# Two of eight adjacency units per non-dual visit multiplied whole in fp32, with statistic tiles rebuilt on GpSimd and ScalarE, a new Pool/Vector split, and output stores moved to the scalar queue

A Trainium2 kernel in raw Bass, reviewed for correctness before it was run.

## The reference

~~~python
import numpy as np
import jax
import jax.numpy as jnp
def _softmax(x, axis=-1):
    return jax.nn.softmax(x, axis=axis)
def _gelu(x):
    return jax.nn.gelu(x, approximate=True)
def _silu(x):
    return jax.nn.silu(x)
def _sigmoid(x):
    return jax.nn.sigmoid(x)
def _layernorm(x, axis=-1, eps=1e-05):
    m = jnp.mean(x, axis=axis, keepdims=True)
    v = jnp.var(x, axis=axis, keepdims=True)
    return (x - m) / jnp.sqrt(v + eps)
def _scatter_add(tgt, idx, src, axis=0):
    return tgt.at[idx].add(src)
def _segment_sum(src, seg, n):
    return jax.ops.segment_sum(src, seg, n)
kernel_name = 'mk_adj_preln_d2_adj_r2_d396db'
def setup_inputs(seed: int=0):
    np.random.seed(seed)
    _w = jnp.asarray
    def _rec_inputs():
        import jax
        import jax.numpy as jnp
        _gk = jax.random.key(seed)
        x = -0.000929 + 1 * jax.random.normal(jax.random.fold_in(_gk, 1), (4096, 128), jnp.float32)
        _a = jax.random.bernoulli(jax.random.fold_in(_gk, 2), 0.00195312, (4096, 4096))
        _a = jnp.logical_or(_a, jnp.swapaxes(_a, -1, -2))
        _a = jnp.logical_or(_a, jnp.eye(4096, dtype=bool))
        _af = _a.astype(jnp.float32)
        _af = _af * jax.random.uniform(jax.random.fold_in(_gk, 3), (4096, 4096), jnp.float32, 0.05, 1)
        adj = _af
        return (x, adj)
    x, adj = _rec_inputs()
    def _L0_gnn_setup():
        import jax, jax.numpy as jnp
        import numpy as np
        N = 4096
        D = 128
        def _xavier(key, shape):
            fan_in, fan_out = shape
            limit = float(np.sqrt(6.0 / (fan_in + fan_out)))
            return jax.random.uniform(key, shape, jnp.float32, -limit, limit)
        key = jax.random.key(seed)
        kH, kA, k1, k2, k3, k4 = jax.random.split(key, 6)
        return {'H': jax.random.normal(kH, (N, D), jnp.float32), 'adj': jax.random.uniform(kA, (N, N), jnp.float32), 'W_l': _xavier(k1, (D, D)), 'W_r': _xavier(k2, (D, D)), 'W_h': _xavier(k3, (D, D)), 'W_g': _xavier(k4, (D, D)), 'gamma': jnp.zeros((1,), jnp.float32)}
    _L0_gnn_all = _L0_gnn_setup()
    _L0_gnn_in = {k: v for k, v in _L0_gnn_all.items() if k in ('W_l', 'W_r', 'W_h', 'W_g', 'gamma')}
    del _L0_gnn_all
    def _L1_gnn_setup():
        import jax, jax.numpy as jnp
        import numpy as np
        IN_F, OUT_F = (128, 128)
        R, LEV, N = (2, 2, 4096)
        JD = (R - 1) * LEV + 1
        key = jax.random.key(seed)
        ks = jax.random.split(key, 7)
        x = jax.random.normal(ks[0], (N, IN_F), dtype=jnp.float32)
        d_list = jax.random.uniform(ks[1], (JD, N), dtype=jnp.float32)
        U = jax.random.normal(ks[2], (N, N), dtype=jnp.float32)
        Vt = jax.random.normal(ks[3], (N, N), dtype=jnp.float32)
        bound = float(np.sqrt(6.0 / (IN_F + OUT_F)))
        weight = jax.random.uniform(ks[4], (IN_F, OUT_F), dtype=jnp.float32, minval=-bound, maxval=bound)
        filt = jax.random.uniform(ks[5], (JD, N), dtype=jnp.float32, minval=0.9, maxval=1.1)
        bias = jnp.zeros((OUT_F,), dtype=jnp.float32)
        return {'x': x, 'd_list': d_list, 'U': U, 'Vt': Vt, 'weight': weight, 'filt': filt, 'bias': bias}
    _L1_gnn_all = _L1_gnn_setup()
    _L1_gnn_in = {k: v for k, v in _L1_gnn_all.items() if k in ('d_list', 'weight', 'filt', 'bias')}
    del _L1_gnn_all
    return {'x': x, 'adj': adj, 'L0_gnn_W_l': _L0_gnn_in['W_l'], 'L0_gnn_W_r': _L0_gnn_in['W_r'], 'L0_gnn_W_h': _L0_gnn_in['W_h'], 'L0_gnn_W_g': _L0_gnn_in['W_g'], 'L0_gnn_gamma': _L0_gnn_in['gamma'], 'L1_gnn_d_list': _L1_gnn_in['d_list'], 'L1_gnn_weight': _L1_gnn_in['weight'], 'L1_gnn_filt': _L1_gnn_in['filt'], 'L1_gnn_bias': _L1_gnn_in['bias']}
def reference(x, adj, L0_gnn_W_l, L0_gnn_W_r, L0_gnn_W_h, L0_gnn_W_g, L0_gnn_gamma, L1_gnn_d_list, L1_gnn_weight, L1_gnn_filt, L1_gnn_bias):
    import jax
    import jax.numpy as jnp
    def _L0_gnn_ref(H, adj, W_l, W_r, W_h, W_g, gamma):
        import jax, jax.numpy as jnp
        import numpy as np
        N = 4096
        D = 128
        def _xavier(key, shape):
            fan_in, fan_out = shape
            limit = float(np.sqrt(6.0 / (fan_in + fan_out)))
            return jax.random.uniform(key, shape, jnp.float32, -limit, limit)
        H_l = H @ W_l
        H_r = H @ W_r
        S = H_l @ H_r.T
        beta = jax.nn.softmax(S, axis=-1)
        B = beta @ H
        O = B @ W_h @ W_g
        return adj @ H + gamma * O
    def _L1_gnn_ref(x, d_list, U, Vt, weight, filt, bias):
        import jax, jax.numpy as jnp
        import numpy as np
        IN_F, OUT_F = (128, 128)
        R, LEV, N = (2, 2, 4096)
        JD = (R - 1) * LEV + 1
        xw = x @ weight
        Vxw = Vt @ xw
        scale = jnp.sum(d_list * filt * d_list, axis=0)
        out = U @ (scale[:, None] * Vxw)
        return out + bias
    h = jnp.maximum(_layernorm(x, axis=-1), 0.0)
    x = x + _L0_gnn_ref(h, adj, L0_gnn_W_l, L0_gnn_W_r, L0_gnn_W_h, L0_gnn_W_g, L0_gnn_gamma)
    h = jnp.maximum(_layernorm(x, axis=-1), 0.0)
    x = x + _L1_gnn_ref(h, L1_gnn_d_list, adj, adj, L1_gnn_weight, L1_gnn_filt, L1_gnn_bias)
    return x
_drawn_inputs = setup_inputs
def setup_inputs(seed=0):
    import zlib
    import numpy as np
    out = dict(_drawn_inputs(seed))
    spreads = {'L1_gnn_bias': (0.0, 0.1)}
    factors = {}
    for name, (base, spread) in spreads.items():
        noise = np.random.default_rng([zlib.crc32(name.encode()), seed]).standard_normal(out[name].shape)
        drawn = base * np.exp(spread * noise) if base else spread * noise
        out[name] = jnp.asarray(drawn.astype(out[name].dtype))
    for name, factor in factors.items():
        out[name] = (out[name] * factor).astype(out[name].dtype)
    return out
~~~

## The kernel before

This version passed the check below.

Parts that the change does not touch are left out, as marked.

~~~python
import concourse.bass as bass
from concourse import mybir
from contextlib import ExitStack
def preln_attention_graph_kernel(nc, x, adj, w_l, w_r, w_h, w_g, gamma, d_list, weight, filt, bias, out):
    f32, f32r = mybir.dt.float32, mybir.dt.float32r
    ALU, ACT, AX = mybir.AluOpType, mybir.ActivationFunctionType, mybir.AxisListType
    N, D = x.shape
    P = 128
    SQ = 32
    NQ = P // SQ
    TILES = N // P
    HALF = N // 2
    SEG = HALF // NQ
    HT = TILES // 2
    EPS = 1e-5
    ROWS = 512
    BLOCKS = ROWS // SQ
    CT = ROWS // P
    GC = HALF // ROWS
    UT = 2
    UNITS = HT // UT
    UE = UT * ROWS
    LU = 4
    LOADS = UNITS // LU
    NT, NH, NL = 4, 8, 4
    LOAD_INC = 16 * NQ
    POOL_E = 704
    RT = 4
    RG = HT // RT
    GROUPS = ((0, (0, 1), False),
              (1, (1, 0), True),
              (1, (1,), False),
              (0, (0, 1), True),
              (1, (1, 0), False),
              (0, (0,), False))
    FIRST_VISIT = [GC * sum(len(x[1]) for x in GROUPS[:g]) for g in range(len(GROUPS))]
    QR = 256
    QCH = N // QR
    QT = QR // P
    SG = 1024
    SUNITS = QT * (N // SG)
    PK = 2
    PUNITS = TILES // PK
    NPT = 4
    ctx = ExitStack()
    with ctx:
        def sb(name, shape, dt=f32):
            return ctx.enter_context(nc.sbuf_tensor(name, shape, dt))
        def sem(name):
            return ctx.enter_context(nc.semaphore(name))
        stat_hi = sb("stat_hi", [P, TILES, D], f32r)
        stat_lo = sb("stat_lo", [P, TILES, D], f32r)
        keys = sb("keys", [P, 2 * N], f32r)
        resid = sb("resid", [P, TILES, D])
# ... lines 55 to 66 left out
        LE = LU * UE
# ... lines 68 to 82 left out
        g_lo = sb("g_lo", [P, D], f32r)
        bias_sb = sb("bias_sb", [P, CT, D])
        gamma_sb = sb("gamma_sb", [P, 1])
        scale = sb("scale", [P, TILES])
# ... lines 87 to 90 left out
        nmax = sb("nmax", [P, 2, QT])
        rsum = sb("rsum", [P, 2, QT])
        coef = sb("coef", [P, 2, QT])
        uT = sb("uT", [P, ROWS])
        bt_half, btT = uT[:, 0:QR], uT[:, QR:2 * QR]
        hn = sb("hn", [P, CT, D])
        zrow = hn
        h2T = sb("h2T", [P, ROWS])
        outb = sb("outb", [P, CT, D])
        bank = [ctx.enter_context(nc.psum_tensor(f"bank{i}", [P, 2 * 512], f32)) for i in range(4)]
        sco_ps = [bank[0], bank[1]]
        pT_ps = [bank[2][:, 0:512], bank[2][:, 512:1024], bank[3][:, 512:1024]]
        pv_ps = bank[3][:, 0:512]
        q_ps = bank[3][:, 512:512 + QR]
        one = [bank[i // 2][:, 512 * (i % 2):512 * (i % 2) + 512] for i in range(8)]
        acc_ps, dual_ps = bank[0], bank[1]
        row_ps, h2_ps, xw_ps = one[4], one[5], one[6]
        st_ps = [one[7], one[6]]
        x_in = sem("x_in"); resid_in = sem("resid_in"); w_in = sem("w_in")
        ident_set = sem("ident_set"); ident_ok = sem("ident_ok")
        dve_step = sem("dve_step")
        stats_ok = sem("stats_ok"); norm_ok = sem("norm_ok"); srow_ok = sem("srow_ok"); products_ok = sem("products_ok")
        key_hi_ok = sem("key_hi_ok")
        pe_setup = sem("pe_setup")
        var_ok = sem("var_ok"); std_ok = sem("std_ok")
        h_ok = sem("h_ok"); hT_ps = sem("hT_ps"); keyT_done = sem("keyT_done"); stat_done = sem("stat_done")
        q_raw = sem("q_raw"); q_split = sem("q_split"); qh_ok = sem("qh_ok")
        sco_raw = sem("sco_raw"); sco_out = sem("sco_out"); max_ok = sem("max_ok"); exp_ok = sem("exp_ok")
        pT_raw = sem("pT_raw"); pT_hi_ok = sem("pT_hi_ok"); pT_ok = sem("pT_ok"); pv_unit = sem("pv_unit")
        bt_half_ok = sem("bt_half_ok"); bt_ok = sem("bt_ok"); att_raw = sem("att_raw"); att_ok = sem("att_ok")
        adj_loaded = [sem(f"adj_loaded{i}") for i in range(LOADS)]
        adj_turned = sem("adj_turned"); hi_ok = sem("hi_ok"); lo_dve = sem("lo_dve"); lo_pool = sem("lo_pool")
        unit_done = sem("unit_done")
        acc_out = sem("acc_out"); dual_out = sem("dual_out"); rows_raw = sem("rows_raw"); rows_ok = sem("rows_ok")
        var2_ok = sem("var2_ok"); std2_ok = sem("std2_ok"); hn_ok = sem("hn_ok")
        h2_raw = sem("h2_raw"); h2T_ok = sem("h2T_ok"); xw_raw = sem("xw_raw"); xw_out = sem("xw_out")
        y_ok = sem("y_ok"); part_raw = sem("part_raw"); part_ok = sem("part_ok")
        st_raw = sem("st_raw"); z_ok = sem("z_ok"); st_hi = sem("st_hi"); st_lo = sem("st_lo")
        out_ready = sem("out_ready"); stored = sem("stored")
        from_one = {"scalar": (acc_out, dual_out, h2T_ok, xw_out), "vector": (rows_ok, y_ok, part_ok, out_ready),
                    "tensor": (rows_raw, h2_raw, part_raw, xw_raw), "sync": (stored,)}
        def start_counts(eng, name):
            for s in from_one[name]:
                eng.sem_inc(s, 1)
        def wait(eng, s, value):
            if isinstance(value, int) and value <= 0:
                return
            eng.wait_ge(s, value + 1 if any(s is x for xs_ in from_one.values() for x in xs_) else value)
        def passes(eng, chunk, flush):
            last = None
            for g in range(len(GROUPS)):
                chunk(g, 0, last)
                with eng.Fori(1, GC) as k:
                    chunk(g, k, (g, k - 1))
                last = (g, GC - 1)
            flush(last)
        def visit_number(g, k, j):
            return FIRST_VISIT[g] + len(GROUPS[g][1]) * k + j
        def ahead(before, plan, u):
            for pos, step in plan:
                if pos == u:
                    step()
        def at(c, size):
            return slice(c, c + size) if isinstance(c, int) else bass.ds(c, size)
        def stacked(t2d, b):
            return t2d[:, P * b:P * (b + 1)]
        def key_columns(kT, g):
            v = kT.rearrange("p (h q b s) -> p h b q s", h=2, q=NQ, s=SQ)
            return v[:, g // (HT // 4), 4 * (g % (HT // 4)):4 * (g % (HT // 4)) + 4]
        def stacked_rows(yh, q):
            return yh.rearrange("p (b q s) -> p q b s", q=NQ, s=SQ)[:, at(q, 1)].rearrange("p q b s -> p (q b) s")
        def tile_of(t3d, t):
            return t3d[:, t, :] if isinstance(t, int) else t3d[:, bass.ds(t, 1), :].rearrange("p a d -> p (a d)")
        W_LOADS = 5 + 1 + CT + 2 * 2 * NQ
        block = ctx.enter_context(nc.Block())
        @block.sync
        def _(sp):
            start_counts(sp, "sync")
            xq = x.rearrange("(h q b s) d -> h q s b d", h=2, q=NQ, s=SQ)
            for h in range(2):
                for q in range(NQ):
                    sp.dma_start(xs[SQ * q:SQ * (q + 1), HT * h:HT * (h + 1), :], xq[h, q]).then_inc(x_in, 16)
            for t, w in ((wl_sb, w_l), (wr_sb, w_r), (wh_sb, w_h), (wg_sb, w_g), (w1_sb[:, :], weight)):
                sp.dma_start(t, w[:, :]).then_inc(w_in, 16)
            sp.dma_start(gamma_sb[:, :], gamma[None, :].to_broadcast([P, 1])).then_inc(w_in, 16)
            for t in range(CT):
                sp.dma_start(bias_sb[:, t, :], bias[None, :].to_broadcast([P, D])).then_inc(w_in, 16)
            for t, w in ((dl, d_list), (fl, filt)):
                for h in range(2):
                    for q in range(NQ):
                        sp.dma_start(t[HT * h:HT * (h + 1), :, SQ * q:SQ * (q + 1)],
                                     w.rearrange("j (h q b s) -> h q b j s", h=2, q=NQ, s=SQ)[h, q]).then_inc(w_in, 16)
            sp.dma_start(resid[:, :, :], x.rearrange("(t p) d -> p t d", p=P)).then_inc(resid_in, 16)
            av = adj.rearrange("(c a r) (h q l w) -> q h c l r a w", a=BLOCKS, r=SQ, h=2, q=NQ, l=LOADS)
            ov = out.rearrange("(c t p) d -> c p t d", t=CT, p=P)
            def load(g, k, j, l, rows):
                cols = GROUPS[g][1]
                v = visit_number(g, k, j)
                if isinstance(v, int) and v == 0:
                    sp.wait_ge(pT_raw, PUNITS * (QCH - 1 + l))
                else:
                    wait(sp, adj_turned, UNITS * v + LU * l - (LOADS - 1) * LU)
                dst = adj_in[l].rearrange("p (a w) -> p a w", a=BLOCKS)
                for q in reversed(range(NQ)):
                    src = av[q, cols[j], at(rows, 1), l]
                    sp.dma_start(dst[SQ * q:SQ * (q + 1)], src.rearrange("c r a w -> (c r) a w"))\
                      .then_inc(adj_loaded[l], 16)
            def store(g, k):
                n = GC * (g - 4) + k
                wait(sp, out_ready, n + 1)
                sp.dma_start(ov[at(GC * GROUPS[g][0] + k, 1)].rearrange("c p t d -> (c p) t d"), outb[:, :, :])\
                  .then_inc(stored, 16)
            def chunk(g, k, after):
                rows = GC * GROUPS[g][0] + k
                if not isinstance(k, int):
                    rows = sp.snap(rows)
                for j in range(len(GROUPS[g][1])):
                    for l in range(LOADS):
                        load(g, k, j, l, rows)
                if after and after[0] >= 4:
                    store(*after)
            passes(sp, chunk, lambda after: store(*after))
            wait(sp, stored, 16 * 2 * GC)
        @block.gpsimd
        def _(pool):
            nc.gpsimd.memset(eps_sb[:, :], EPS).then_inc(ident_ok, 1)
            nc.gpsimd.memset(ident[:, :], 0.0).then_inc(ident_set, 1)
            pool.wait_ge(ident_set, 1)
            nc.gpsimd.affine_select(out=ident[:, :], in_=ident[:, :], compare_op=ALU.not_equal, fill=1.0,
                                    base=0, pattern=[[-1, P]], channel_multiplier=1).then_inc(ident_ok, 1)
            def chunk(g, k, after):
                for j in range(len(GROUPS[g][1])):
                    for u in range(UNITS):
                        n = UNITS * visit_number(g, k, j) + u
                        wait(pool, hi_ok, n + 1)
                        wait(pool, unit_done, n - NL + 1)
                        nc.gpsimd.tensor_tensor(adj_lo[u % NL][:, 0:POOL_E], turned[u % NT][:, 0:POOL_E],
                                                adj_hi[u % NH][:, 0:POOL_E].bitcast(f32), ALU.subtract)\
                          .then_inc(lo_pool, 1)
            passes(pool, chunk, lambda after: None)
        @block.vector
        def _(dve):
            start_counts(dve, "vector")
            count = [0]
            def link(ins):
                count[0] = count[0] + 1
                ins.then_inc(dve_step, 1)
                dve.wait_ge(dve_step, count[0])
            def mean_and_var(t0, t1):
                m = [mom[:, i, t0:t1] for i in range(6)]
                s = stats[:, t0:t1, :]
                link(nc.vector.tensor_tensor(m[0], s[:, :, 1], s[:, :, 4], ALU.add))
                link(nc.vector.tensor_tensor(m[1], s[:, :, 1], s[:, :, 4], ALU.subtract))
                link(nc.vector.tensor_tensor(m[3], s[:, :, 2], s[:, :, 5], ALU.add))
                link(nc.vector.tensor_scalar(m[2], m[0], 0.5, None, ALU.mult))
                link(nc.vector.scalar_tensor_tensor(m[4], m[1], 0.25, m[1], ALU.mult, ALU.mult))
                return nc.vector.scalar_tensor_tensor(m[5], m[3], 1.0 / D, m[4], ALU.mult, ALU.add)
            dve.wait_ge(x_in, 16 * 2 * NQ)
            with dve.Fori(0, TILES - 3, 4) as t0:
                for t in range(4):
                    nc.vector.bn_stats(tile_of(stats, t0 + t), tile_of(xs, t0 + t)).then_inc(stats_ok, 1)
            dve.wait_ge(stats_ok, TILES)
            mean_and_var(0, TILES).then_inc(var_ok, 1)
            dve.wait_ge(std_ok, 1)
            link(nc.vector.reciprocal(mom[:, 1, :], mom[:, 0, :]))
            with dve.Fori(0, TILES - 3, 4) as t0:
                for t in range(4):
                    nc.vector.tensor_scalar(tile_of(xs, t0 + t), tile_of(xs, t0 + t), mom[:, 2, at(t0 + t, 1)],
                                            mom[:, 1, at(t0 + t, 1)], ALU.subtract, ALU.mult).then_inc(norm_ok, 1)
            dve.wait_ge(norm_ok, TILES)
            G = TILES // 4
            for g in range(4):
                h = xs[:, G * g:G * (g + 1), :]
                nc.vector.tensor_scalar(h, h, 0.0, None, ALU.max).then_inc(h_ok, 1)
            for g in range(4):
                dve.wait_ge(stat_done, g + 1)
# ... lines 267 to 272 left out
            link(nc.vector.tensor_tensor(srow, fl[:, 0, :], fl[:, 1, :], ALU.add))
            nc.vector.tensor_tensor(srow, srow, fl[:, 2, :], ALU.add).then_inc(srow_ok, 1)
            dve.wait_ge(pe_setup, 1)
            nc.vector.tensor_copy(wT[:, :, :], one[0][:, 0:3 * D].rearrange("p (a d) -> p a d", a=3))\
# ... lines 277 to 282 left out
            for g in range(TILES // 4):
# ... lines 284 to 286 left out
                ps = one[2 + g % 2].rearrange("p (b q s) -> p b q s", b=4, q=NQ)
                nc.vector.tensor_tensor(lo, ps, hi.bitcast(f32), ALU.subtract).then_inc(keyT_done, 1)
            dve.wait_ge(resid_in, 16)
            def q_part(c):
                wait(dve, qh_ok, c + 1)
                nc.vector.tensor_tensor(q_lo, q_ps, q_hi.bitcast(f32), ALU.subtract).then_inc(q_split, 1)
            def score_part(c, h):
                wait(dve, pT_raw, PUNITS * (c - 1))
                for u in range(SUNITS):
                    wait(dve, sco_raw, SUNITS * c + u + 1)
# ... lines 297 to 306 left out
            def prob_part(c):
                for u in range(PUNITS):
# ... lines 309 to 311 left out
                    nc.vector.tensor_tensor(s[:, :, 1, :], pT_ps[u % 3].rearrange("p (k r) -> p k r", k=PK),
                                            s[:, :, 0, :].bitcast(f32), ALU.subtract).then_inc(pT_ok, 1)
                wait(dve, bt_half_ok, c + 1)
                nc.vector.tensor_tensor(btT, pv_ps[:, 0:QR], bt_half, ALU.add).then_inc(bt_ok, 1)
            def att_part(c, h, base):
                wait(dve, exp_ok, c + 1)
# ... lines 318 to 338 left out
            with dve.Fori(1, QCH - 4, 2) as c:
                step(c, 1)
                step(c + 1, 0)
            c = QCH - 3
            step(c, 1)
            score_part(c + 2, 1)
            att_part(c, 1, base0 + 2 * c)
            prob_part(c + 1)
            att_part(c + 1, 0, base0 + 2 * (c + 1))
            prob_part(c + 2)
            att_part(c + 2, 1, base0 + 2 * (c + 2))
            dve.wait_ge(att_ok, QCH)
            def turn(v, u):
                n = UNITS * v + u
                l = u // LU
                if u % LU == 0:
                    wait(dve, adj_loaded[l], LOAD_INC * (v + 1))
                wait(dve, hi_ok, n - NT + 1)
                wait(dve, lo_pool, n - NT + 1)
                src = adj_in[l].rearrange("p (a b s) -> p b a s", a=BLOCKS, s=SQ)[:, UT * (u % LU):UT * (u % LU) + UT]
                dst = turned[u % NT].rearrange("p (b a s) -> p b a s", b=UT, s=SQ)
                nc.vector.transpose(dst, src).then_inc(adj_turned, 1)
            def low(v, u):
                n = UNITS * v + u
                wait(dve, hi_ok, n + 1)
                wait(dve, unit_done, n - NL + 1)
                nc.vector.tensor_tensor(adj_lo[u % NL][:, POOL_E:], turned[u % NT][:, POOL_E:],
                                        adj_hi[u % NH][:, POOL_E:].bitcast(f32), ALU.subtract).then_inc(lo_dve, 1)
            LN_LINKS = 1 + 5 + 1
            base_rows = count[0]
            def rows_first(c):
                count[0] = base_rows + LN_LINKS * c
                wait(dve, rows_raw, c + 1)
                r = resid[:, at(CT * c, CT), :]
                wait(dve, h2_raw, c)
                nc.vector.tensor_tensor(hn[:, :, :], row_ps.rearrange("p (t d) -> p t d", t=CT), r, ALU.add)\
                  .then_inc(rows_ok, 1)
                wait(dve, rows_ok, c + 1)
                for t in range(CT):
                    nc.vector.bn_stats(stats[:, t, :], hn[:, t, :])
                link(nc.vector.tensor_tensor(r, hn[:, :, :], bias_sb[:, :, :], ALU.add))
                mean_and_var(0, CT).then_inc(var2_ok, 1)
            def rows_second(c):
                count[0] = base_rows + LN_LINKS * c + 6
# ... lines 383 to 388 left out
            def add_y(k):
                wait(dve, acc_out, 2 * GC + k + 1)
                y = stacked_rows(yT, k)
                nc.vector.tensor_tensor(y, uT[:, :].rearrange("p (b s) -> p b s", s=SQ), y, ALU.add).then_inc(y_ok, 1)
            def add_part(k):
                wait(dve, part_raw, k + 1)
                r = resid[:, at(CT * k, CT), :]
                nc.vector.tensor_tensor(r, h2_ps.rearrange("p (t d) -> p t d", t=CT), r, ALU.add).then_inc(part_ok, 1)
            def rows_out(g, k):
                n = GC * (g - 4) + k
                wait(dve, rows_raw, 2 * GC + n + 1)
                wait(dve, stored, 16 * n)
                nc.vector.tensor_tensor(outb[:, :, :], row_ps.rearrange("p (t d) -> p t d", t=CT),
                                        resid[:, at(CT * (GC * GROUPS[g][0] + k), CT), :], ALU.add).then_inc(out_ready, 1)
            def restack(g, i):
                m = RG * g + i
                ps = st_ps[i % 2].rearrange("p (t d) -> p t d", t=RT)
                t0 = HT * GROUPS[g][0] + RT * i
                if g < 2:
                    dve.wait_ge(st_hi, m + 1)
                    nc.vector.tensor_tensor(xw_lo[:, t0:t0 + RT, :], ps, xw_hi[:, t0:t0 + RT, :].bitcast(f32),
                                            ALU.subtract).then_inc(st_lo, 1)
                else:
                    dve.wait_ge(st_raw, m + 1)
                    dve.wait_ge(st_lo, m)
                    for t in range(RT):
                        last = nc.vector.tensor_scalar(zrow[:, t, :], ps[:, t, :], scale[:, t0 + t:t0 + t + 1], None,
                                                       ALU.mult)
                    last.then_inc(z_ok, 1)
                    dve.wait_ge(st_hi, m + 1)
                    nc.vector.tensor_tensor(stat_lo[:, t0:t0 + RT, :], zrow[:, :, :],
                                            stat_hi[:, t0:t0 + RT, :].bitcast(f32), ALU.subtract).then_inc(st_lo, 1)
            def plan_of(after, g):
                if not after:
                    return []
# ... lines 424 to 433 left out
                else:
                    plan = [(6, lambda: rows_out(a, k))]
                if a < g and a < 4:
                    start, by = {0: (8, 1), 1: (3, 0), 2: (5, 1), 3: (6, 1)}[a]
                    plan += [(start + by * i, lambda i=i: restack(a, i)) for i in range(RG)]
                return plan
            turn(0, 0)
            def chunk(g, k, after):
                plan = plan_of(after, g)
                for j in range(len(GROUPS[g][1])):
                    v = visit_number(g, k, j)
                    for u in range(UNITS):
                        ahead(after, plan, UNITS * j + u)
                        if u < UNITS - 1:
                            turn(v, u + 1)
                        elif not (g == len(GROUPS) - 1 and isinstance(k, int) and k == GC - 1):
                            turn(v + 1, 0)
                        low(v, u)
            def flush(after):
                rows_out(*after)
            last = None
            for g in range(len(GROUPS)):
                chunk(g, 0, last)
                end = GC if g < len(GROUPS) - 1 else GC - 1
                with dve.Fori(1, end) as k:
                    chunk(g, k, (g, k - 1))
                if end < GC:
                    chunk(g, GC - 1, (g, GC - 2))
                last = (g, GC - 1)
            flush(last)
        @block.scalar
        def _(act):
# ... lines 466 to 469 left out
            G = TILES // 4
            for g in range(4):
                act.wait_ge(h_ok, g + 1)
                nc.scalar.activation(stat_hi[:, G * g:G * (g + 1), :], xs[:, G * g:G * (g + 1), :],
                                     ACT.Copy).then_inc(stat_done, 1)
            for g in range(TILES // 4):
                act.wait_ge(hT_ps, g + 1)
                hi = key_columns(keyT_hi, g)
                ps = one[2 + g % 2].rearrange("p (b q s) -> p b q s", b=4, q=NQ)
                nc.scalar.activation(hi, ps, ACT.Copy).then_inc(key_hi_ok, 1)
            def q_part(c):
                wait(act, q_raw, c + 1)
                wait(act, sco_raw, SUNITS * c)
                nc.scalar.activation(q_hi, q_ps, ACT.Copy).then_inc(qh_ok, 1)
            def exp_part(c, h):
                wait(act, max_ok, c + 1)
# ... lines 486 to 489 left out
            def prob_part(c):
                for u in range(PUNITS):
                    n = PUNITS * c + u
                    wait(act, pT_raw, n + 1)
                    wait(act, pv_unit, n - NPT + 1)
                    nc.scalar.activation(probT[:, u % NPT][:, :, 0, :],
                                         pT_ps[u % 3].rearrange("p (k r) -> p k r", k=PK), ACT.Copy)\
                      .then_inc(pT_hi_ok, 1)
                wait(act, pv_unit, PUNITS * (c + 1))
                nc.scalar.activation(bt_half, pv_ps[:, QR:2 * QR], ACT.Copy).then_inc(bt_half_ok, 1)
            q_part(0)
            q_part(1)
# ... lines 502 to 513 left out
            prob_part(QCH - 1)
            def take(g, k):
                o = GC * g + k
                wait(act, unit_done, UNITS * (visit_number(g, k, len(GROUPS[g][1]) - 1) + 1))
                src = acc_ps[:, at(512 * (k % 2), 512)]
                if g == 3:
                    wait(act, st_raw, RG * 3)
                    nc.scalar.activation(stacked_rows(yT, k), src.rearrange("p (b s) -> p b s", s=SQ), ACT.Copy)\
                      .then_inc(acc_out, 1)
# ... lines 523 to 525 left out
                elif g == 2:
                    wait(act, rows_raw, 2 * GC)
                    wait(act, y_ok, k)
                else:
                    wait(act, y_ok, GC)
                    wait(act, rows_raw, 2 * GC + GC * (g - 4) + k)
                nc.scalar.activation(uT[:, :], src, ACT.Copy).then_inc(acc_out, 1)
            def take_dual(g, k):
                src = dual_ps[:, at(512 * (k % 2), 512)]
                if g == 1:
                    dst, src = stacked_rows(yT, k), src.rearrange("p (b s) -> p b s", s=SQ)
                else:
                    dst = h2T[:, :]
                    wait(act, xw_raw, 2 * GC)
                    wait(act, part_raw, k)
                wait(act, unit_done, UNITS * (visit_number(g, k, len(GROUPS[g][1]) - 1) + 1))
                nc.scalar.activation(dst, src, ACT.Copy).then_inc(dual_out, 1)
            def std2(c):
                wait(act, var2_ok, c + 1)
                nc.scalar.activation(mom[:, 0, 0:CT], mom[:, 5, 0:CT], ACT.Sqrt, bias=eps_sb[:, 0:1]).then_inc(std2_ok, 1)
            def relu_out(c):
                wait(act, h2_raw, c + 1)
                wait(act, xw_raw, c)
                nc.scalar.activation(h2T[:, :], h2_ps, ACT.Relu).then_inc(h2T_ok, 1)
            def take_xw(g, k):
                wait(act, xw_raw, GC * g + k + 1)
                if g == 1:
                    wait(act, st_raw, RG)
                nc.scalar.activation(stacked_rows(xwT, k), xw_ps.rearrange("p (b s) -> p b s", s=SQ), ACT.Copy)\
                  .then_inc(xw_out, 1)
            def restack(g, i):
                m = RG * g + i
                t0 = HT * GROUPS[g][0] + RT * i
                if g < 2:
                    act.wait_ge(st_raw, m + 1)
                    nc.scalar.activation(xw_hi[:, t0:t0 + RT, :], st_ps[i % 2].rearrange("p (t d) -> p t d", t=RT),
                                         ACT.Copy).then_inc(st_hi, 1)
                else:
                    act.wait_ge(z_ok, m - 2 * RG + 1)
                    nc.scalar.activation(stat_hi[:, t0:t0 + RT, :], zrow[:, :, :], ACT.Copy).then_inc(st_hi, 1)
            def plan_of(after, g):
                if not after:
                    return []
                a, k = after
                c = GC * a + k
                if a < 2:
                    at_take, at_std, at_relu, at_xw = ({1: (2, 4, 6, 7), 2: (3, 3, 3, 3)}.get(g) if a < g
                                                       else (3, 7, 11, 13))
                    plan = [(at_take, lambda: take(a, k))]
                    if a == 1:
                        plan += [(at_take, lambda: take_dual(a, k))]
                    plan += [(at_std, lambda: std2(c)), (at_relu, lambda: relu_out(c)), (at_xw, lambda: take_xw(a, k))]
                elif a == 2:
                    plan = [(3, lambda: take(a, k))]
                elif a == 3:
                    plan = [(3, lambda: take(a, k)), (3, lambda: take_dual(a, k))]
                else:
                    plan = [(3, lambda: take(a, k))]
                if a < g and a < 4:
                    start, by = {0: (8, 1), 1: (3, 0), 2: (6, 1), 3: (7, 1)}[a]
                    plan += [(start + by * i, lambda i=i: restack(a, i)) for i in range(RG)]
                return plan
            def chunk(g, k, after):
                plan = plan_of(after, g)
                for j in range(len(GROUPS[g][1])):
                    for u in range(UNITS):
                        ahead(after, plan, UNITS * j + u)
                        n = UNITS * visit_number(g, k, j) + u
                        wait(act, adj_turned, n + 1)
                        wait(act, unit_done, n - NH + 1)
                        nc.scalar.activation(adj_hi[u % NH], turned[u % NT], ACT.Copy).then_inc(hi_ok, 1)
            passes(act, chunk, lambda after: take(*after))
        @block.tensor
        def _(pe):
            start_counts(pe, "tensor")
            mm, tr = nc.tensor.matmul, nc.tensor.transpose
            pe.wait_ge(ident_ok, 2)
            pe.wait_ge(w_in, 16 * W_LOADS)
            for i, w in enumerate((wl_sb, wr_sb, wh_sb)):
                last = tr(one[0][:, D * i:D * (i + 1)], w, ident[:, :])
            last.then_inc(pe_setup, 1)
# ... lines 607 to 618 left out
            def queries(c):
                wait(pe, q_split, c)
                wait(pe, pT_ok, PUNITS * (c - 2))
                k_hi, k_lo = keyT_hi[:, at(QR * c, QR)], keyT_lo[:, at(QR * c, QR)]
                mm(q_ps, g_hi[:, :], k_hi, start=True, stop=False)
                mm(q_ps, g_hi[:, :], k_lo, start=False, stop=False)
                mm(q_ps, g_lo[:, :], k_hi, start=False, stop=True).then_inc(q_raw, 1)
            def score_part(c):
                wait(pe, q_split, c + 1)
# ... lines 628 to 637 left out
            def prob_turn(c, h, u):
                n = PUNITS * c + u
                wait(pe, pT_ok, n - 2 if u >= 3 else PUNITS * c)
                if u == 2:
                    wait(pe, q_split, c + 3 if not isinstance(c, int) or c + 3 <= QCH else QCH)
                for k in range(PK):
                    for t in range(QT):
                        last = tr(pT_ps[u % 3][:, QR * k + P * t:QR * k + P * (t + 1)],
                                  stacked(scores[:, h, t, :], PK * u + k), ident[:, :])
                last.then_inc(pT_raw, 1)
            def prob_use(c, u):
                wait(pe, pT_ok, PUNITS * c + u + 1)
                for k in range(PK):
                    b = PK * u + k
# ... lines 652 to 683 left out
            def step(c, h):
# ... lines 685 to 687 left out
                prob_part(c, h)
            with pe.Fori(1, QCH - 4, 2) as c:
                step(c, 1)
                step(c + 1, 0)
            c = QCH - 3
            step(c, 1)
            score_part(c + 2)
            att_rows(c)
            prob_part(c + 1, 0)
            att_rows(c + 1)
            prob_part(c + 2, 1)
            att_rows(c + 2)
            stats_of = ((stat_hi, stat_lo), (stat_hi, stat_lo), (xw_hi, xw_lo), (xw_hi, xw_lo),
                        (stat_hi, stat_lo), (stat_hi, stat_lo))
            dual_stats_of = {1: (xw_hi, xw_lo), 3: (stat_hi, stat_lo)}
            def unit(g, k, j, u, acc, dual):
                n = UNITS * visit_number(g, k, j) + u
                cols = GROUPS[g][1]
                wait(pe, lo_pool, n + 1)
                wait(pe, lo_dve, n + 1)
                if isinstance(k, int) and k == 0 and g in (1, 3, 4) and j == 1:
                    wait(pe, st_lo, RG * {1: 0, 3: 2, 4: 3}[g] + UT * u // RT + 1)
                for b in range(UT):
                    t = HT * cols[j] + UT * u + b
                    hi, lo = adj_hi[u % NH][:, ROWS * b:ROWS * (b + 1)], adj_lo[u % NL][:, ROWS * b:ROWS * (b + 1)]
                    begin, end = u == 0 and b == 0, u == UNITS - 1 and b == UT - 1
                    if dual is not None:
                        s_hi, s_lo = dual_stats_of[g]
                        mm(dual, s_hi[:, t, :], hi, start=begin, stop=False)
                        mm(dual, s_hi[:, t, :], lo, start=False, stop=False)
                        mm(dual, s_lo[:, t, :], hi, start=False, stop=end)
                    s_hi, s_lo = stats_of[g]
                    mm(acc, s_hi[:, t, :], hi, start=begin and j == 0, stop=False)
                    mm(acc, s_hi[:, t, :], lo, start=False, stop=False)
                    last = mm(acc, s_lo[:, t, :], hi, start=False, stop=end and j == len(cols) - 1)
                last.then_inc(unit_done, 1)
            def sum_rows(g, k):
                wait(pe, acc_out, GC * g + k + 1)
                if g < 2:
                    wait(pe, rows_ok, GC * g + k)
                else:
                    wait(pe, out_ready, GC * (g - 4) + k)
                for t in range(CT):
                    last = tr(row_ps[:, P * t:P * (t + 1)], uT[:, P * t:P * (t + 1)], ident[:, :])
# ... lines 732 to 744 left out
            def times_weight(c):
                wait(pe, h2T_ok, c + 1)
                wait(pe, xw_out, c)
                mm(xw_ps, w1_sb[:, :], h2T[:, :], start=True, stop=True).then_inc(xw_raw, 1)
            def restack(g, i):
                m = RG * g + i
                if i == 0:
# ... lines 752 to 755 left out
                    else:
                        wait(pe, acc_out, 4 * GC)
                wait(pe, st_lo, m - 1)
                for t in range(RT):
                    last = tr(st_ps[i % 2][:, P * t:P * (t + 1)], stacked(xwT if g < 2 else yT, RT * i + t), ident[:, :])
                last.then_inc(st_raw, 1)
            def plan_of(after, g):
                if not after:
                    return []
# ... lines 765 to 775 left out
                if a < g and a < 4:
                    start, by = {0: (7, 1), 1: (0, 0), 2: (4, 1), 3: (5, 1)}[a]
                    plan += [(start + by * i, lambda i=i: restack(a, i)) for i in range(RG)]
                    if a == 1:
                        plan += [(0, lambda: pe.wait_ge(st_lo, 2 * RG))]
                return plan
            def chunk(g, k, after):
                plan = plan_of(after, g)
                acc = acc_ps[:, at(512 * (k % 2), 512)]
# ... lines 785 to 794 left out
_INS = ['x', 'adj', 'L0_gnn_W_l', 'L0_gnn_W_r', 'L0_gnn_W_h', 'L0_gnn_W_g', 'L0_gnn_gamma', 'L1_gnn_d_list',
        'L1_gnn_weight', 'L1_gnn_filt', 'L1_gnn_bias']
_OUTS = [((4096, 128), 'float32')]
def kernel(**inputs):
# ... lines 799 to 804 left out
    for name in _INS:
        a = _np.ascontiguousarray(inputs[name])
        arrays[f"in_{name}_dram"] = a
        args.append(nc.dram_tensor(f"in_{name}_dram", a.shape, _mybir.dt.from_np(a.dtype), kind="ExternalInput").ap())
    for i, (shape, dtype) in enumerate(_OUTS):
        dt = _mybir.dt.from_np(_np.dtype(dtype))
        args.append(nc.dram_tensor(f"out_{i}_dram", shape, dt, kind="ExternalOutput").ap())
# ... lines 812 to 815 left out
~~~

## The change

For units 1 and 5 of every visit without a dual product, the kernel skips the hi/lo split of the transposed adjacency and runs one fp32 matmul on `turned` in place of three f32r matmuls. This takes work off ScalarE, VectorE and GpSimd. The matching fp32 statistic tiles are made once per half in buffers idle at that time (`yT`, `xwT`, `outb`, `bias_sb`), by `add_whole` on GpSimd or by extra copies in ScalarE's `restack`. The counters `hi_ok`, `lo_pool` and `lo_dve` keep their unit numbering because the unit after a whole one adds 2. Stores move from the sync queue to ScalarE's queue.

~~~diff
--- before.py
+++ after.py
@@ -24,16 +24,19 @@
     LOADS = UNITS // LU
     NT, NH, NL = 4, 8, 4
     LOAD_INC = 16 * NQ
     POOL_E = 704
+    POOL_E_SINGLE = 832
+    WHOLE = (1, 5)
     RT = 4
     RG = HT // RT
     GROUPS = ((0, (0, 1), False),
               (1, (1, 0), True),
               (1, (1,), False),
               (0, (0, 1), True),
               (1, (1, 0), False),
               (0, (0,), False))
+    DUAL = [[x[2] and j == len(x[1]) - 1 for j in range(len(x[1]))] for x in GROUPS]
     FIRST_VISIT = [GC * sum(len(x[1]) for x in GROUPS[:g]) for g in range(len(GROUPS))]
     QR = 256
     QCH = N // QR
     QT = QR // P
@@ -96,8 +99,13 @@
         hn = sb("hn", [P, CT, D])
         zrow = hn
         h2T = sb("h2T", [P, ROWS])
         outb = sb("outb", [P, CT, D])
+        WT = UT * len(WHOLE)
+        xwT_tiles, yT_tiles = (t[:, 0:WT * D].rearrange("p (t d) -> p t d", d=D) for t in (xwT, yT))
+        h_whole = [yT_tiles, outb]
+        xw_whole = [xwT_tiles, outb]
+        z_whole = [xwT_tiles, bias_sb]
         bank = [ctx.enter_context(nc.psum_tensor(f"bank{i}", [P, 2 * 512], f32)) for i in range(4)]
         sco_ps = [bank[0], bank[1]]
         pT_ps = [bank[2][:, 0:512], bank[2][:, 512:1024], bank[3][:, 512:1024]]
         pv_ps = bank[3][:, 0:512]
@@ -124,8 +132,9 @@
         acc_out = sem("acc_out"); dual_out = sem("dual_out"); rows_raw = sem("rows_raw"); rows_ok = sem("rows_ok")
         var2_ok = sem("var2_ok"); std2_ok = sem("std2_ok"); hn_ok = sem("hn_ok")
         h2_raw = sem("h2_raw"); h2T_ok = sem("h2T_ok"); xw_raw = sem("xw_raw"); xw_out = sem("xw_out")
         y_ok = sem("y_ok"); part_raw = sem("part_raw"); part_ok = sem("part_ok")
+        whole_ok = sem("whole_ok")
         st_raw = sem("st_raw"); z_ok = sem("z_ok"); st_hi = sem("st_hi"); st_lo = sem("st_lo")
         out_ready = sem("out_ready"); stored = sem("stored")
         from_one = {"scalar": (acc_out, dual_out, h2T_ok, xw_out), "vector": (rows_ok, y_ok, part_ok, out_ready),
                     "tensor": (rows_raw, h2_raw, part_raw, xw_raw), "sync": (stored,)}
@@ -145,8 +154,12 @@
                 last = (g, GC - 1)
             flush(last)
         def visit_number(g, k, j):
             return FIRST_VISIT[g] + len(GROUPS[g][1]) * k + j
+        def is_whole(g, j, u):
+            return u in WHOLE and not DUAL[g][j]
+        def split_count(g, j, u):
+            return 2 if u and is_whole(g, j, u - 1) else 1
         def ahead(before, plan, u):
             for pos, step in plan:
                 if pos == u:
                     step()
@@ -181,9 +194,8 @@
                         sp.dma_start(t[HT * h:HT * (h + 1), :, SQ * q:SQ * (q + 1)],
                                      w.rearrange("j (h q b s) -> h q b j s", h=2, q=NQ, s=SQ)[h, q]).then_inc(w_in, 16)
             sp.dma_start(resid[:, :, :], x.rearrange("(t p) d -> p t d", p=P)).then_inc(resid_in, 16)
             av = adj.rearrange("(c a r) (h q l w) -> q h c l r a w", a=BLOCKS, r=SQ, h=2, q=NQ, l=LOADS)
-            ov = out.rearrange("(c t p) d -> c p t d", t=CT, p=P)
             def load(g, k, j, l, rows):
                 cols = GROUPS[g][1]
                 v = visit_number(g, k, j)
                 if isinstance(v, int) and v == 0:
@@ -194,40 +206,47 @@
                 for q in reversed(range(NQ)):
                     src = av[q, cols[j], at(rows, 1), l]
                     sp.dma_start(dst[SQ * q:SQ * (q + 1)], src.rearrange("c r a w -> (c r) a w"))\
                       .then_inc(adj_loaded[l], 16)
-            def store(g, k):
-                n = GC * (g - 4) + k
-                wait(sp, out_ready, n + 1)
-                sp.dma_start(ov[at(GC * GROUPS[g][0] + k, 1)].rearrange("c p t d -> (c p) t d"), outb[:, :, :])\
-                  .then_inc(stored, 16)
             def chunk(g, k, after):
                 rows = GC * GROUPS[g][0] + k
                 if not isinstance(k, int):
                     rows = sp.snap(rows)
                 for j in range(len(GROUPS[g][1])):
                     for l in range(LOADS):
                         load(g, k, j, l, rows)
-                if after and after[0] >= 4:
-                    store(*after)
-            passes(sp, chunk, lambda after: store(*after))
+            passes(sp, chunk, lambda after: None)
             wait(sp, stored, 16 * 2 * GC)
         @block.gpsimd
         def _(pool):
             nc.gpsimd.memset(eps_sb[:, :], EPS).then_inc(ident_ok, 1)
             nc.gpsimd.memset(ident[:, :], 0.0).then_inc(ident_set, 1)
             pool.wait_ge(ident_set, 1)
             nc.gpsimd.affine_select(out=ident[:, :], in_=ident[:, :], compare_op=ALU.not_equal, fill=1.0,
                                     base=0, pattern=[[-1, P]], channel_multiplier=1).then_inc(ident_ok, 1)
+            def add_whole(dst, hi, lo, half):
+                for w, u in enumerate(WHOLE):
+                    t = HT * half + UT * u
+                    nc.gpsimd.tensor_tensor(dst[half][:, UT * w:UT * (w + 1), :], hi[:, t:t + UT, :].bitcast(f32),
+                                            lo[:, t:t + UT, :].bitcast(f32), ALU.add).then_inc(whole_ok, 1)
+            add_whole(h_whole, stat_hi, stat_lo, 1)
+            pool.wait_ge(pT_raw, PUNITS * QCH)
+            add_whole(h_whole, stat_hi, stat_lo, 0)
             def chunk(g, k, after):
                 for j in range(len(GROUPS[g][1])):
+                    e = POOL_E if DUAL[g][j] else POOL_E_SINGLE
                     for u in range(UNITS):
+                        if g == 2 and isinstance(k, int) and u == UNITS - 1:
+                            pool.wait_ge(st_lo, 2 * RG)
+                            add_whole(xw_whole, xw_hi, xw_lo, 0)
+                        if is_whole(g, j, u):
+                            continue
                         n = UNITS * visit_number(g, k, j) + u
                         wait(pool, hi_ok, n + 1)
                         wait(pool, unit_done, n - NL + 1)
-                        nc.gpsimd.tensor_tensor(adj_lo[u % NL][:, 0:POOL_E], turned[u % NT][:, 0:POOL_E],
-                                                adj_hi[u % NH][:, 0:POOL_E].bitcast(f32), ALU.subtract)\
-                          .then_inc(lo_pool, 1)
+                        nc.gpsimd.tensor_tensor(adj_lo[u % NL][:, 0:e], turned[u % NT][:, 0:e],
+                                                adj_hi[u % NH][:, 0:e].bitcast(f32), ALU.subtract)\
+                          .then_inc(lo_pool, split_count(g, j, u))
             passes(pool, chunk, lambda after: None)
         @block.vector
         def _(dve):
             start_counts(dve, "vector")
@@ -352,19 +371,24 @@
                 n = UNITS * v + u
                 l = u // LU
                 if u % LU == 0:
                     wait(dve, adj_loaded[l], LOAD_INC * (v + 1))
-                wait(dve, hi_ok, n - NT + 1)
-                wait(dve, lo_pool, n - NT + 1)
+                if u in WHOLE:
+                    wait(dve, unit_done, n - NT + 1)
+                else:
+                    wait(dve, hi_ok, n - NT + 1)
+                    wait(dve, lo_pool, n - NT + 1)
                 src = adj_in[l].rearrange("p (a b s) -> p b a s", a=BLOCKS, s=SQ)[:, UT * (u % LU):UT * (u % LU) + UT]
                 dst = turned[u % NT].rearrange("p (b a s) -> p b a s", b=UT, s=SQ)
                 nc.vector.transpose(dst, src).then_inc(adj_turned, 1)
-            def low(v, u):
+            def low(g, j, v, u):
                 n = UNITS * v + u
+                e = POOL_E if DUAL[g][j] else POOL_E_SINGLE
                 wait(dve, hi_ok, n + 1)
                 wait(dve, unit_done, n - NL + 1)
-                nc.vector.tensor_tensor(adj_lo[u % NL][:, POOL_E:], turned[u % NT][:, POOL_E:],
-                                        adj_hi[u % NH][:, POOL_E:].bitcast(f32), ALU.subtract).then_inc(lo_dve, 1)
+                nc.vector.tensor_tensor(adj_lo[u % NL][:, e:], turned[u % NT][:, e:],
+                                        adj_hi[u % NH][:, e:].bitcast(f32), ALU.subtract)\
+                  .then_inc(lo_dve, split_count(g, j, u))
             LN_LINKS = 1 + 5 + 1
             base_rows = count[0]
             def rows_first(c):
                 count[0] = base_rows + LN_LINKS * c
@@ -447,9 +471,10 @@
                         if u < UNITS - 1:
                             turn(v, u + 1)
                         elif not (g == len(GROUPS) - 1 and isinstance(k, int) and k == GC - 1):
                             turn(v + 1, 0)
-                        low(v, u)
+                        if not is_whole(g, j, u):
+                            low(g, j, v, u)
             def flush(after):
                 rows_out(*after)
             last = None
             for g in range(len(GROUPS)):
@@ -539,8 +564,13 @@
                     wait(act, xw_raw, 2 * GC)
                     wait(act, part_raw, k)
                 wait(act, unit_done, UNITS * (visit_number(g, k, len(GROUPS[g][1]) - 1) + 1))
                 nc.scalar.activation(dst, src, ACT.Copy).then_inc(dual_out, 1)
+            ov = out.rearrange("(c t p) d -> c p t d", t=CT, p=P)
+            def store(g, k):
+                wait(act, out_ready, GC * (g - 4) + k + 1)
+                nc.scalar.dma_start(ov[at(GC * GROUPS[g][0] + k, 1)].rearrange("c p t d -> (c p) t d"),
+                                    outb[:, :, :]).then_inc(stored, 16)
             def std2(c):
                 wait(act, var2_ok, c + 1)
                 nc.scalar.activation(mom[:, 0, 0:CT], mom[:, 5, 0:CT], ACT.Sqrt, bias=eps_sb[:, 0:1]).then_inc(std2_ok, 1)
             def relu_out(c):
@@ -554,15 +584,24 @@
                 nc.scalar.activation(stacked_rows(xwT, k), xw_ps.rearrange("p (b s) -> p b s", s=SQ), ACT.Copy)\
                   .then_inc(xw_out, 1)
             def restack(g, i):
                 m = RG * g + i
-                t0 = HT * GROUPS[g][0] + RT * i
+                half = GROUPS[g][0]
+                t0 = HT * half + RT * i
+                rows = st_ps[i % 2].rearrange("p (t d) -> p t d", t=RT) if g < 2 else zrow
                 if g < 2:
                     act.wait_ge(st_raw, m + 1)
+                else:
+                    act.wait_ge(z_ok, m - 2 * RG + 1)
+                for w, u in enumerate(WHOLE):
+                    if UT * u // RT == i and g > 0:
+                        t = UT * u - RT * i
+                        nc.scalar.activation((xw_whole if g < 2 else z_whole)[half][:, UT * w:UT * (w + 1), :],
+                                             rows[:, t:t + UT, :], ACT.Copy)
+                if g < 2:
                     nc.scalar.activation(xw_hi[:, t0:t0 + RT, :], st_ps[i % 2].rearrange("p (t d) -> p t d", t=RT),
                                          ACT.Copy).then_inc(st_hi, 1)
                 else:
-                    act.wait_ge(z_ok, m - 2 * RG + 1)
                     nc.scalar.activation(stat_hi[:, t0:t0 + RT, :], zrow[:, :, :], ACT.Copy).then_inc(st_hi, 1)
             def plan_of(after, g):
                 if not after:
                     return []
@@ -579,9 +618,9 @@
                     plan = [(3, lambda: take(a, k))]
                 elif a == 3:
                     plan = [(3, lambda: take(a, k)), (3, lambda: take_dual(a, k))]
                 else:
-                    plan = [(3, lambda: take(a, k))]
+                    plan = [(3, lambda: take(a, k)), (7, lambda: store(a, k))]
                 if a < g and a < 4:
                     start, by = {0: (8, 1), 1: (3, 0), 2: (6, 1), 3: (7, 1)}[a]
                     plan += [(start + by * i, lambda i=i: restack(a, i)) for i in range(RG)]
                 return plan
@@ -589,13 +628,19 @@
                 plan = plan_of(after, g)
                 for j in range(len(GROUPS[g][1])):
                     for u in range(UNITS):
                         ahead(after, plan, UNITS * j + u)
+                        if is_whole(g, j, u):
+                            continue
                         n = UNITS * visit_number(g, k, j) + u
                         wait(act, adj_turned, n + 1)
                         wait(act, unit_done, n - NH + 1)
-                        nc.scalar.activation(adj_hi[u % NH], turned[u % NT], ACT.Copy).then_inc(hi_ok, 1)
-            passes(act, chunk, lambda after: take(*after))
+                        nc.scalar.activation(adj_hi[u % NH], turned[u % NT], ACT.Copy)\
+                          .then_inc(hi_ok, split_count(g, j, u))
+            def flush(after):
+                take(*after)
+                store(*after)
+            passes(act, chunk, flush)
         @block.tensor
         def _(pe):
             start_counts(pe, "tensor")
             mm, tr = nc.tensor.matmul, nc.tensor.transpose
@@ -698,18 +743,31 @@
             prob_part(c + 2, 1)
             att_rows(c + 2)
             stats_of = ((stat_hi, stat_lo), (stat_hi, stat_lo), (xw_hi, xw_lo), (xw_hi, xw_lo),
                         (stat_hi, stat_lo), (stat_hi, stat_lo))
+            whole_of = (h_whole, h_whole, xw_whole, xw_whole, z_whole, z_whole)
+            whole_made = {(0, 0): 2, (0, 1): 0, (3, 0): 4}
             dual_stats_of = {1: (xw_hi, xw_lo), 3: (stat_hi, stat_lo)}
             def unit(g, k, j, u, acc, dual):
                 n = UNITS * visit_number(g, k, j) + u
                 cols = GROUPS[g][1]
-                wait(pe, lo_pool, n + 1)
-                wait(pe, lo_dve, n + 1)
+                whole = is_whole(g, j, u)
+                if whole:
+                    wait(pe, adj_turned, n + 1)
+                    if isinstance(k, int) and (g, j) in whole_made:
+                        wait(pe, whole_ok, whole_made[g, j] + WHOLE.index(u) + 1)
+                else:
+                    wait(pe, lo_pool, n + 1)
+                    wait(pe, lo_dve, n + 1)
                 if isinstance(k, int) and k == 0 and g in (1, 3, 4) and j == 1:
                     wait(pe, st_lo, RG * {1: 0, 3: 2, 4: 3}[g] + UT * u // RT + 1)
                 for b in range(UT):
                     t = HT * cols[j] + UT * u + b
+                    if whole:
+                        w = UT * WHOLE.index(u) + b
+                        last = mm(acc, whole_of[g][cols[j]][:, w, :], turned[u % NT][:, ROWS * b:ROWS * (b + 1)],
+                                  start=False, stop=False)
+                        continue
                     hi, lo = adj_hi[u % NH][:, ROWS * b:ROWS * (b + 1)], adj_lo[u % NL][:, ROWS * b:ROWS * (b + 1)]
                     begin, end = u == 0 and b == 0, u == UNITS - 1 and b == UT - 1
                     if dual is not None:
                         s_hi, s_lo = dual_stats_of[g]
~~~

## The check

The check is the build for the chip, then a run in the instruction-level simulator with its race detector on. The run must end, and the outputs must be finite and agree with the reference within bounds. The ways it can end:

A. it passes
B. a data race: two accesses to the same memory (SBUF, PSUM or DRAM) that nothing orders, a PSUM bank conflict among them
C. a semaphore race: a wait that different increments can meet, or an increment or clear that is not ordered with a wait and can change what the wait sees
D. deadlock or hang: instructions wait on each other for ever, whether the build finds the cycle, the simulator stops, or the run times out
E. NaN or inf turns up in an output or on the way
F. wrong values: finite, but they differ from the reference by more than the check allows
G. a read of memory that was never written or still holds another tile's data, or an access out of bounds
H. the build refuses the kernel: no space, an operand or instruction that the hardware rules do not allow, or a check of the builder such as low-precision accumulation
I. the chip stops the program with an error

## The review, before the run

**Least trusted: the first `add_whole` on GpSimd.** The Pool stream is now two memsets, `pool.wait_ge(ident_set, 1)`, `affine_select`, and then directly `add_whole(h_whole, stat_hi, stat_lo, 1)`.
- With `HT = 16`, `UT = 2` and `WHOLE = (1, 5)`, it reads tiles 18–19 and 26–27 of `stat_hi` and `stat_lo` into `outb`.
- `stat_hi` is written by ScalarE after `act.wait_ge(h_ok, g + 1)`, and signals `stat_done`. That follows the x DMAs (`x_in`), all the bn_stats, the square root and the normalisation.
- VectorE's residual pass follows `dve.wait_ge(stat_done, g + 1)`.
- Pool waits on none of these. `ident_set` is Pool's own semaphore and says nothing about ScalarE or VectorE.
- `pool.wait_ge(pT_raw, PUNITS * QCH)` comes after this call, so it protects only the half-0 call.

Pool therefore reads the statistics within the first instructions, long before x has landed. Pool's read and ScalarE's later write of `stat_hi` are unordered, and the same holds for `stat_lo`. The bytes are also unwritten at that point. PE's `whole_ok` waits for 1 and 2 only prove that Pool finished the bad addition. Group 0 `j = 1` and group 1 `j = 0` would then consume it. A wait for the completed hi/lo split was needed before the first call.

**Counts**
- In a non-dual visit `hi_ok` receives increments 1, 2, 1, 1, 2, 1 at u = 0, 2, 3, 4, 6, 7, for a total of 8. Each split unit ends at n+1. `lo_pool` and `lo_dve` match.
- Dual visits add 1 eight times. Safe.
- `whole_ok`: h half 1 gives 1–2, h half 0 gives 3–4, xw half 0 gives 5–6. `whole_made` uses bases 0, 2 and 4 for those. Safe.

**Reuse of `turned`**
- Slot 1 holds only units 1 and 5. `turn` waits `unit_done >= n - 3`, so PE has finished unit n-4, whether whole or dual. Safe.
- Other slots still wait on `hi_ok` and `lo_pool`; their n-4 occupant is always split. VectorE's own read precedes in program order.
- PE reads a whole unit after `adj_turned >= n + 1`. Safe.
- `adj_hi` and `adj_lo` keep their `unit_done` guards. Safe.

**Borrowed buffers**
- `yT_tiles` is last read in group 0 `j = 0`; `take_dual(1, ...)` writes `yT` after the relevant `unit_done`. Safe.
- `outb` as h is last read in group 1 `j = 0`. ScalarE's `restack(1)` overwrites it after `st_raw`. Group 2 PE has `pe.wait_ge(st_lo, 2 * RG)`. Safe.
- `xwT_tiles` is written by Pool after `st_lo >= 8`, when the xw transposes are finished. `restack(3)` replaces it after group 3. Safe.
- `bias_sb` is overwritten in `restack(2)` behind `z_ok`, after VectorE's last bias addition. Safe.
- z for group 4 `j = 1` is covered by the existing `st_lo` wait.

**Stores.** ScalarE waits for `out_ready` before its DMA. VectorE keeps `wait(dve, stored, 16 * n)`, and sync still drains `stored`. VectorE does `rows_out` at position 6 and ScalarE stores at 7, so no cycle appears.

**Shapes and numerics**
- Whole matmuls use `start=False, stop=False` between units 0 and 7, so accumulation flags stay right.
- Each output is 512 fp32 columns, one bank, as the Trainium skill's PSUM page requires.
- hi+lo rebuilds the fp32 statistic.
- The 832 boundary is shared by Pool and VectorE.

The main uncertainty is how the fault surfaces first. The race detector may name the Pool read against the ScalarE write, or the NaN or unwritten read may stop the run sooner.

A 2%, B 45%, C 2%, D 2%, E 24%, F 1%, G 22%, H 2%, I 0%.

Forecast: B

## The result

The version read memory that it had not written, or went out of bounds.

~~~text
RuntimeError: Attempt to read data for sbuf tensor stat_hi (id: 6) accessed memory that's uninitialized
~~~

## The repair

A later version passed the same check. Against the failing version:

~~~diff
--- before.py
+++ after.py
@@ -222,18 +222,19 @@
             nc.gpsimd.memset(ident[:, :], 0.0).then_inc(ident_set, 1)
             pool.wait_ge(ident_set, 1)
             nc.gpsimd.affine_select(out=ident[:, :], in_=ident[:, :], compare_op=ALU.not_equal, fill=1.0,
                                     base=0, pattern=[[-1, P]], channel_multiplier=1).then_inc(ident_ok, 1)
             def add_whole(dst, hi, lo, half):
                 for w, u in enumerate(WHOLE):
                     t = HT * half + UT * u
                     nc.gpsimd.tensor_tensor(dst[half][:, UT * w:UT * (w + 1), :], hi[:, t:t + UT, :].bitcast(f32),
                                             lo[:, t:t + UT, :].bitcast(f32), ALU.add).then_inc(whole_ok, 1)
+            pool.wait_ge(keyT_done, 1)
             add_whole(h_whole, stat_hi, stat_lo, 1)
             pool.wait_ge(pT_raw, PUNITS * QCH)
             add_whole(h_whole, stat_hi, stat_lo, 0)
             def chunk(g, k, after):
                 for j in range(len(GROUPS[g][1])):
                     e = POOL_E if DUAL[g][j] else POOL_E_SINGLE
                     for u in range(UNITS):
                         if g == 2 and isinstance(k, int) and u == UNITS - 1:
                             pool.wait_ge(st_lo, 2 * RG)
@@ -371,18 +372,19 @@
                 n = UNITS * v + u
                 l = u // LU
                 if u % LU == 0:
                     wait(dve, adj_loaded[l], LOAD_INC * (v + 1))
                 if u in WHOLE:
                     wait(dve, unit_done, n - NT + 1)
                 else:
                     wait(dve, hi_ok, n - NT + 1)
                     wait(dve, lo_pool, n - NT + 1)
+                    wait(dve, lo_dve, n - NT + 1)
                 src = adj_in[l].rearrange("p (a b s) -> p b a s", a=BLOCKS, s=SQ)[:, UT * (u % LU):UT * (u % LU) + UT]
                 dst = turned[u % NT].rearrange("p (b a s) -> p b a s", b=UT, s=SQ)
                 nc.vector.transpose(dst, src).then_inc(adj_turned, 1)
             def low(g, j, v, u):
                 n = UNITS * v + u
                 e = POOL_E if DUAL[g][j] else POOL_E_SINGLE
                 wait(dve, hi_ok, n + 1)
                 wait(dve, unit_done, n - NL + 1)
                 nc.vector.tensor_tensor(adj_lo[u % NL][:, e:], turned[u % NT][:, e:],
~~~

## Which parts matter

Each of these was run through the same check:

- only the part of the repair at lines 231 to 231 (from `add_whole(h_whole, stat_hi, stat_lo, 1)`) of the failing version: failed with a data race ("RaceCondition: Single-core race (core 0) / WRITE(raw) without proper synchronization with prior op READ(raw) which is DVE instruction #600, but this WRITE is only synchronized with DVE instructions through #599. / Prior Instruction I-2162 : DVE TensorTensor wait:S[hi_ok]>=4 out=[dt.float32r@split_set+12096:[[12288, 128], [1, 192]]] in=[dt.float32@raw_set+8000:[[16384, 128], [1, 192]], dt.float32@split_set+3904:[[12288, 128], [1, 192]]] op=AluOpType.subtract  update:S[lo_dve]++1")
- only the part of the repair at lines 380 to 380 (from `src = adj_in[l].rearrange("p (a b s) -> p b a s", a=BLOCKS, s=SQ)[:, U`) of the failing version: read memory that it had not written, or went out of bounds, as before

## Why

The failing call is the first GpSimd use of the statistic tiles. After `affine_select`, the Pool stream goes straight into `add_whole(h_whole, stat_hi, stat_lo, 1)`. The only wait before it is `pool.wait_ge(ident_set, 1)`, which Pool's own memset satisfies. With `HT = 16` and `WHOLE = (1, 5)`, the call reads tiles 18–19 and 26–27.

ScalarE writes `stat_hi` only after `act.wait_ge(h_ok, g + 1)`. That is behind the x loads (`dve.wait_ge(x_in, 16 * 2 * NQ)`), the statistics, the square root and the normalisation. None of this holds Pool, so Pool gets there first. The first operand of the addition is `hi`, and the simulator stops with "Attempt to read data for sbuf tensor stat_hi (id: 6) accessed memory that's uninitialized". The line `pool.wait_ge(pT_raw, PUNITS * QCH)` stands after this call and does not guard it.

The repair's `pool.wait_ge(keyT_done, 1)` removes the message. VectorE raises `keyT_done` in its key loop. In code order that loop follows `for g in range(4):` with `dve.wait_ge(stat_done, g + 1)`, so one increment means all four `stat_hi` writes are finished. This is a real ordering edge, so it cures the fault. The first writer of `stat_lo` is not in the printed lines. That the same wait covers it rests on the repaired version passing.

The runs of parts show a second, independent fault. With the `keyT_done` wait alone, the run gets past the uninitialised read and fails with a data race on VectorE. The prior reader waits `hi_ok>=4` and covers 192 columns, which is 1024 − 832. It is therefore `low` for n = 3, the first visit's unit 3, reading `turned[3]`. The next write to that slot is `turn` for n = 7.

VectorE's order there is turn 4, low 3, turn 5, low 4, turn 6, turn 7.
- Before the change, low 5 stood between turn 6 and turn 7 and waited `hi_ok >= 6`. ScalarE's unit 5 needs `adj_turned >= 6`, so that wait proved turn 5 complete, and turn 5 comes after low 3.
- Unit 5 is now whole and low 5 is skipped. The strongest remaining wait is low 4's `hi_ok >= 5`, which proves only turn 4, the instruction just before low 3.

This matches "DVE instruction #600" against "through #599".

The added `wait(dve, lo_dve, n - NT + 1)` asks for `lo_dve >= 4` at n = 7. The increments are 1, 2 and 1 at units 0, 2 and 3, so low 3 must have finished. This line has nothing to do with the uninitialised read: with it alone, the version failed as before. Both lines are needed to pass.

The evidence does not show whether the second race would give wrong values.

## On a chip

The Pool read can do harm: by the code nothing holds Pool back, so `outb` can be built from whatever SBUF held before ScalarE wrote the statistics, and PE would multiply with it after `whole_ok`. The Trainium skill's architecture overview says engines run in parallel and synchronise only through semaphores. Harm from the second, same-engine race on `turned` is not settled by anything shown.

## The review in hindsight

The review named the cause: Pool reads `stat_hi` with only `ident_set` behind it, and "the bytes are also unwritten at that point". It then forecast B at 45% and gave G 22%. Its own sequence favoured G: if Pool reads long before x has landed, the read comes before any write, and a simulator that checks for unwritten memory stops at the read itself.

The review missed the second fault. It accepted the split slots of `turned` with "VectorE's own read precedes in program order." That assumed program order on one engine is enough, without checking what had ordered the pair before. Listing VectorE's stream as turn 4, low 3, turn 5, low 4, turn 6, turn 7 would have shown that the skipped low 5 carried the last useful wait, `hi_ok >= n + 1`. The Trainium skill's VectorE page also warns that the engine's drain does not make a same-engine read after a write safe; the pair here is a write after a read.

The counts of `hi_ok`, `lo_dve` and `lo_pool` were worked out correctly.

## What to carry to other kernels

When an engine gains a new read, find the wait in that engine's own stream that reaches the writer; a later wait, or a consumer's wait on the result, does not cover it. If a read like Pool's `tensor_tensor` read of `stat_hi` here comes before any write in the simulated run, expect an uninitialised-read stop before a race report. When a change skips an instruction, list the waits that went with it and ask which other pairs they ordered, including a read and a later write on the same engine.
